# A change to a kernel

A Trainium2 kernel in raw Bass. Each change is traced through the code before it is run; then its result is given, and at the end why.

## The inputs

The reference program's inputs, by name, type and shape:

~~~text
x: float32 [4, 512, 512]
ctx_512: float32 [4, 512, 128]
mask_SxS2_bk1: bool [512, 512]
mask_BxS2_bf0: bool [4, 512]
L0_xattn_Wq: float32 [128, 128]
L0_xattn_bq: float32 [128]
L0_xattn_Wk: float32 [128, 128]
L0_xattn_bk: float32 [128]
L0_ffn_router_w: float32 [512, 8]
L0_ffn_gate_up_w: float32 [8, 512, 512]
L0_ffn_down_w: float32 [8, 256, 512]
L0_ffn_shared_gate_w: float32 [512, 256]
L0_ffn_shared_up_w: float32 [512, 256]
L0_ffn_shared_down_w: float32 [256, 512]
~~~

## The kernel

This version passes the check below. Parts that the changes do not touch are left out, as marked.

~~~python
import numpy as np
import concourse.bass as bass
from concourse import mybir
from contextlib import ExitStack
P = 128
B, S, D, H = 4, 512, 512, 128
T = B * S
TILES = T // P
RT = S // P
# ... lines 10 to 16 stand in the diff
SCALING = float(H) ** -0.5
BIG = 3e38
MASKED = -1e30
# ... lines 20 to 27 stand in the diff
    out_t = out.rearrange("(t p) d -> t p d", p=P)
    xn_dram = nc.dram_tensor("xn_rows", (T, D), f32, kind="Internal").ap()
    xn_t = xn_dram.rearrange("(t p) d -> t p d", p=P)
    stack = ExitStack()
    with stack:
        def sb(name, shape, dt=f32):
            return stack.enter_context(nc.sbuf_tensor(name, shape, dt))
        def sem(name):
# ... lines 36 to 67 stand in the diff
        mv2 = sb("mv2", [P, SLOTS, 2])
        ve1 = sb("ve1", [P, SLOTS])
        ve2 = sb("ve2", [P, SLOTS])
        rstd1 = sb("rstd1", [P, SLOTS])
        rstd2 = sb("rstd2", [P, SLOTS])
# ... lines 73 to 87 stand in the diff
        jscatter = sb("jscatter", [P, ROUTED], i32)
        gidx = sb("gidx", [P, SLOTS, 1], i32)
        sidx = sb("sidx", [P, SLOTS, 1], i32)
        NG = ROUTED + 1
        spare = [0]
        def old(name_, shape):
            n = int(np.prod(shape[1:]))
            at, spare[0] = spare[0], spare[0] + n
            letters = "abc"[:len(shape) - 1]
# ... lines 97 to 130 stand in the diff
        hole = sb("hole", [P, ROUTED])
        jf = sb("jf", [P, ROUTED])
        bank = [stack.enter_context(nc.psum_tensor(f"bank{i}", [P, 512], f32)) for i in range(8)]
        ps_score = bank[0:2]
        ps_xnT = bank[2:4]
        ps_logit = bank[4]
# ... lines 137 to 152 stand in the diff
        wT_ps, wT_ready, ctxT_ps, ctxT_ready, proj_ps, proj_ready = (
            sem("wT_ps"), sem("wT_ready"), sem("ctxT_ps"), sem("ctxT_ready"), sem("proj_ps"), sem("proj_ready"))
        bq_ready = sem("bq_ready")
        q_ready, score_ps, xstat, bn1_s, bn2_s, ve1_s, ve2_s = (
            sem("q_ready"), sem("score_ps"), sem("xstat"), sem("bn1_s"), sem("bn2_s"), sem("ve1_s"), sem("ve2_s"))
        rstd1_s, rstd2_s, pen_s, raw_s, max_s, nbias_s, exp_s, rinv_s, x2_s, mv2_s, xn_s = (
# ... lines 159 to 167 stand in the diff
        consts_s, prob_s, G_s, R_s, OB_s = sem("consts_s"), sem("prob_s"), sem("G_s"), sem("R_s"), sem("OB_s")
        rsum_s, rsraw_s = sem("rsum_s"), sem("rsraw_s")
        gidx_s, sidx_s = sem("gidx_s"), sem("sidx_s")
        pool_step, dve_step = sem("pool_step"), sem("dve_step")
        first_table = sem("first_table")
        block = stack.enter_context(nc.Block())
        def shift(q, r, by):
            return q + (r + by) // SLOTS, (r + by) % SLOTS
        def before(engine, value):
            if not isinstance(value, int):
                value = engine.snap(engine.to_reg(value))
                engine.wait_ge(c_pool, 1)
            return value
        def num(q, r):
            return SLOTS * q + r
# ... lines 183 to 201 stand in the diff
                sp.dma_start(out_t[t], x2[:, r, :]).then_inc(st_x2[r], 16)
                if not last:
# ... lines 204 to 214 stand in the diff
                    sp.wait_ge(st_x2[r], 16 * B)
                else:
                    sp.wait_ge(y_s, n - SLOTS + 1)
                    sp.wait_ge(jxT_ps, n - SLOTS + 1)
                sp.wait_ge(st_xn[r], 16 * B)
                sp.dma_start(xg[:, r, :], xn_t[n]).then_inc(ld_xg[r], 16)
                sp.dma_start(x2[:, r, :], out_t[n]).then_inc(ld_x2[r], 16)
            def shared_store(q, r):
                n = num(q, r)
                sp.wait_ge(y_s, n + 1)
# ... lines 225 to 236 stand in the diff
            def then(ins):
                steps[0] += 1
                ins.then_inc(pool_step, 1)
# ... lines 240 to 244 left out
            g.memset(ones[:], 1.0)
            g.memset(mhalf[:], -0.5).then_inc(c_pool, 1)
# ... lines 247 to 256 stand in the diff
            pool.wait_ge(pen_ready0, 2)
            def penalty(q, r):
                if not (isinstance(q, int) and q == 0):
                    pool.wait_ge(max_s, before(pool, num(q, r) - SLOTS + 1))
                g.tensor_tensor(pen[:, r, :], mask_pen[:, r, :], kpad_pen[:, q, :], ALU.add).then_inc(pen_s, 1)
            def inv_std(q, r, stat_s, mv, ve, ve_s, rstd, rstd_s):
                t = num(q, r)
                pool.wait_ge(stat_s, before(pool, t + 1))
# ... lines 265 to 270 stand in the diff
                    inv_std(nq, nr, xstat, mv1, ve1, ve1_s, rstd1, rstd1_s)
                    penalty(nq, nr)
# ... lines 273 to 280 stand in the diff
            with pool.Fori(1, B - 1) as b:
                for r in range(RT):
# ... lines 283 to 292 left out
            iota(idx8, [[0, TILES], [-1, E]], E, 0).then_inc(first_table, 1)
            iota(k128, [[0, E], [P, TILES]], 0, 0)
            iota(a128[:], [[P, NG]], 1, 0)
            iota(tok1[:], [[0, K], [P, TILES]], 1, 1)
            iota(iota1[:], [[1, P]], 1, 0)
            iota(pidx[:], [[0, 1]], T + 1, 1)
# ... lines 299 to 306 stand in the diff
                                 ALU.mult))
            g.tensor_tensor(R[:, :, 0], R[:, :, 0],
                            tok1[:].rearrange("p k t -> p (k t)").unsqueeze(2).to_broadcast([P, K * TILES, ROUTED]),
                            ALU.mult).then_inc(R_s, 1)
            pool.wait_ge(table_s, 1)
            def gather(q, r):
                n = num(q, r)
                pool.wait_ge(jxT_ps, before(pool, n - SLOTS + 1))
                g.tensor_copy(gidx[:, r, :], jgather[:, bass.ds(n - TILES, 1)]).then_inc(gidx_s, 1)
                pool.wait_ge(gidx_s, before(pool, n - TILES + 1))
                g.indirect_dma_start(
                    out=xg[:, r, :], out_offset=None, in_=xn_dram,
                    in_offset=bass.IndirectOffsetOnAxis(ap=gidx[:, r, :], axis=0),
                    bounds_check=T - 1).then_inc(gt_xg[r], 16)
            def scatter(q, r, after_scatter=True):
                n = num(q, r)
                g.tensor_copy(sidx[:, r, :], jscatter[:, bass.ds(n - TILES, 1)]).then_inc(sidx_s, 1)
                pool.wait_ge(sidx_s, before(pool, n - TILES + 1))
                pool.wait_ge(y_s, before(pool, n + 1))
                if after_scatter:
                    pq, pr = shift(q, r, -1)
                    pool.wait_ge(add_y[pr], before(pool, 16 * (pq - J0 + 1)))
                g.indirect_dma_start(
                    out=out, out_offset=bass.IndirectOffsetOnAxis(ap=sidx[:, r, :], axis=0),
                    in_=y[:, r, :], in_offset=None, bounds_check=T + P - 1, compute_op=ALU.add).then_inc(add_y[r], 16)
            for r in range(SLOTS):
                gather(J0, r)
            for r in range(SLOTS):
                pool.wait_ge(st_y[r], 16 * J0)
# ... lines 336 to 350 left out
            for r in range(SLOTS):
                pool.wait_ge(add_y[r], 16 * (QL + (1 if r < ROUTED % SLOTS else 0)))
        @block.scalar
        def _(act):
            a = nc.scalar
            act.dma_start(mask_in[:], mask.rearrange("(r p) s -> p r s", p=P)).then_inc(ld_mask, 16)
            act.dma_start(kpad_in[:].rearrange("p b s -> p (b s)"),
                          kpad.rearrange("b s -> (b s)").partition_broadcast(P)).then_inc(ld_mask, 16)
            act.wait_ge(ld_small, 64)
            a.mul(bqk[:, 0:1], bqk[:, 0:1], SCALING).then_inc(bq_ready, 1)
            act.wait_ge(wT_ps, 1)
            a.copy(wqkT[:].rearrange("p w o -> p (w o)"), ps_proj[0][:, 0:2 * H]).then_inc(wT_ready, 1)
            act.wait_ge(bq_ready, 1)
            for b in range(B):
                act.wait_ge(ctxT_ps, b + 1)
                a.copy(ctxT[:, b % 2, :], ps_ctxT[:]).then_inc(ctxT_ready, 1)
# ... lines 367 to 370 left out
            def q_copy(q, r):
# ... lines 372 to 374 left out
                a.copy(q_tile[:, r, :], qT[:, bass.ds(P * t, P)]).then_inc(q_ready, 1)
            def expo(q, r):
                t = num(q, r)
                act.wait_ge(nbias_s, t + 1)
                a.activation(sc[:, r, :], sc[:, r, :], ACT.Exp, bias=nbias[:, r:r + 1], scale=rstd1[:, r:r + 1],
                             accum_out=rowsum[:, r:r + 1]).then_inc(exp_s, 1)
            def xnT_copy(q, r):
# ... lines 382 to 387 stand in the diff
                if not early(tq):
# ... lines 389 to 398 stand in the diff
                for d in range(RT):
                    step(*shift(b, LAG, d))
            for t in range(TILES - LAG, TILES):
                step(t // RT, t % RT, drop_q=True)
            xnT_copy(B - 1, RT - 2)
# ... lines 404 to 490 stand in the diff
                if not (isinstance(q, int) and q == 0):
                    dve.wait_ge(st_xn[r], 16 * q)
                    dve.wait_ge(xnT_ps, t - SLOTS + 1)
# ... lines 494 to 509 stand in the diff
                for d in range(RT):
# ... lines 511 to 518 stand in the diff
                steps[0] += 1
                ins.then_inc(dve_step, 1)
# ... lines 521 to 523 left out
            def choose():
                dve.wait_ge(first_table, 1)
                dve.wait_ge(lg_s, 1)
                src = lg[:]
                for k in range(K):
# ... lines 529 to 533 left out
                    if k == 0:
                        then(v.scalar_tensor_tensor(lg2, oh[:, 0], -BIG, lg[:], ALU.mult, ALU.add))
                        src = lg2
                v.tensor_scalar(top[:], top[:], -88.0, BIG, ALU.max, ALU.min).then_inc(top_s, 1)
                v.tensor_tensor(ohs[:], oh[:, 0], oh[:, 1], ALU.add).then_inc(oh_s, 1)
            def count():
# ... lines 540 to 543 left out
                v.reciprocal(prob[:], prob[:]).then_inc(prob_s, 1)
# ... lines 545 to 566 left out
            def job_of_choice():
                then(v.tensor_tensor(G, wide(slots, [P, K * TILES, NG]),
                                     a128[:].unsqueeze(1).to_broadcast([P, K * TILES, NG]), ALU.is_ge))
                v.tensor_reduce(acol[:], G[:, :, 1:NG], X, ALU.add).then_inc(G_s, 1)
                dve.wait_ge(G_s, 1)
                then(v.scalar_tensor_tensor(bcol[:], acol[:], -float(P), slots, ALU.mult, ALU.add))
            def row_of_choice(half):
                c0, c1 = half * TILES, (half + 1) * TILES
                v.tensor_tensor(OB[:, c0:c1], iota1[:].unsqueeze(1).to_broadcast([P, TILES, P]),
                                wide(bcol[:, c0:c1], [P, TILES, P]), ALU.is_equal).then_inc(OB_s, 1)
            def job_experts():
                then(v.tensor_scalar(ntile[:, 0], ntile[:, 3], float(P), 1.0, ALU.mult, ALU.add))
# ... lines 579 to 585 stand in the diff
                v.tensor_scalar(jgather[:], amap[:, 0], -1.0, 0.0, ALU.add, ALU.max)
# ... lines 587 to 605 stand in the diff
                if isinstance(q, int) and 0 < q <= J0:
                    dve.wait_ge(st_y[r], 16 * q)
                elif not isinstance(q, int) or q > J0:
                    dve.wait_ge(add_y[r], 16 * (q - J0))
                if shared:
                    dve.wait_ge(ld_x2[r], 16 * (q + 1))
# ... lines 612 to 624 stand in the diff
            count()
            job_step(0, 3, shared=True)
# ... lines 627 to 630 left out
            row_of_choice(0)
            job_step(1, 2, shared=True)
# ... lines 633 to 657 stand in the diff
            tn = nc.tensor
            pe.wait_ge(c_pool, 1)
            pe.wait_ge(ld_small, 64)
            for w in range(2):
                last = tn.transpose(ps_proj[0][:, w * H:(w + 1) * H], wqk[:, w, :], ident[:])
            last.then_inc(wT_ps, 1)
            pe.wait_ge(ld_ctx, 16)
            for b in range(B):
                if b:
                    pe.wait_ge(ctxT_ready, b)
                for r in range(RT):
                    last = tn.transpose(ps_ctxT[:, r * P:(r + 1) * P], ctx_in[:, b * RT + r, :], ident[:])
                last.then_inc(ctxT_ps, 1)
# ... lines 671 to 673 left out
                for w in range(2):
                    if b:
                        pe.wait_ge(proj_ready, 2 * b - 1 + w)
                    tn.matmul(ps_proj[w][:], wqkT[:, w, :], ctxT[:, b % 2, :], start=True, stop=True).then_inc(proj_ps, 1)
            pe.wait_ge(proj_ready, 2 * B)
            pe.wait_ge(ld_rw, 16)
            def scores(q, r):
                t = num(q, r)
                pe.wait_ge(q_ready, t + 1)
                if not (isinstance(q, int) and num(q, r) < 2):
                    pe.wait_ge(raw_s, t - 1)
                tn.matmul(ps_score[r % 2][:], q_tile[:, r, :], kT[:, bass.ds(S * q, S)], start=True,
                          stop=True).then_inc(score_ps, 1)
            def xn_transpose(q, r):
# ... lines 688 to 691 left out
                for k in range(KC):
                    last = tn.transpose(ps_xnT[r % 2][:, k * P:(k + 1) * P], xn[:, r, k * P:(k + 1) * P], ident[:])
                last.then_inc(xnT_ps, 1)
            def logits(q, r):
                t = num(q, r)
                pe.wait_ge(xnT_ready, t + 1)
                for k in range(KC):
                    last = tn.matmul(ps_logit[:, bass.ds(E * t, E)], xT[:, r % 2, k, :], rw[:, k, :],
                                     start=(k == 0), stop=(k == KC - 1))
                last.then_inc(logit_ps, 1)
            def step(q, r, last=False):
                if not last:
                    scores(*shift(q, r, 1))
                pq, pr = shift(q, r, -2)
# ... lines 706 to 719 left out
            def x_transpose(q, r):
                n = num(q, r)
                if isinstance(q, int) and q < J0:
# ... lines 723 to 760 stand in the diff
                if not early(pq):
                    h_transpose(pq, pr)
                gate_up(q, r)
                if not last:
                    x_transpose(*shift(q, r, 1))
                if not early(pq):
                    down(pq, pr)
# ... lines 768 to 774 stand in the diff
            pe.wait_ge(oh_s, 1)
            tn.matmul(ps_rank[:, 0:TILES * E], triangle[:], ohs[:].rearrange("p t e -> p (t e)"), start=True, stop=True)
# ... lines 777 to 782 left out
            for i in range(K * TILES):
                last = tn.matmul(ps_map[:, 0:2 * ROUTED], OB[:, i, :], R[:, i].rearrange("p a j -> p (a j)"),
                                 start=(i == 0), stop=(i == K * TILES - 1))
            last.then_inc(map_ps, 1)
# ... lines 787 to 794 stand in the diff
                    job_step(q, r)
            for r in range(JOBS % SLOTS):
# ... lines 797 to 800 left out
        'L0_xattn_bk', 'L0_ffn_router_w', 'L0_ffn_gate_up_w', 'L0_ffn_down_w', 'L0_ffn_shared_gate_w',
        'L0_ffn_shared_up_w', 'L0_ffn_shared_down_w']
# ... lines 803 to 809 stand in the diff
        arrays[f"in_{name}"] = a
        args.append(nc.dram_tensor(f"in_{name}", a.shape, mybir.dt.from_np(a.dtype), kind="ExternalInput").ap())
# ... lines 812 to 815 left out
~~~

## The check

Each version is built for the chip and then run in the instruction-level simulator with its race detector on. The run must end, and the outputs must be finite and agree with the reference within bounds. A version can fail by a data race, a semaphore race, a deadlock, NaN or inf, wrong values, a read of memory that it has not written, or a refusal by the build. The simulator fills memory that was never written with NaN and refuses most reads of bytes that still belong to an earlier tile.

## Change 1, to the kernel above

~~~diff
--- before.py
+++ after.py
@@ -10,7 +10,9 @@
 KC = D // P
 E, K, I = 8, 2, 256
 IC = I // P
-SHARED = E
+SHARED = 0
+LATE = E // 2 + 2
+CH = 2
 ROUTED = (K * T + E * (P - 1)) // P
 JOBS = TILES + ROUTED
 EPS = 1e-5
@@ -20,8 +22,10 @@
 LAG = 2
 HEAD = RT + LAG
 LOOP_END = B - 1
+SCRATCH = 2048
 SLOTS = 4
 def build(nc, x, ctx, mask, kpad, wq, bq, wk, bk, router_w, gate_up_w, down_w, sg_w, su_w, sd_w, out):
+    f32r = mybir.dt.float32r
     f32, bf16, i32, u8 = mybir.dt.float32, mybir.dt.bfloat16, mybir.dt.int32, mybir.dt.uint8
     ALU, ACT, X = mybir.AluOpType, mybir.ActivationFunctionType, mybir.AxisListType.X
     x_t = x.rearrange("b (r p) d -> (b r) p d", p=P)
@@ -36,32 +40,53 @@
             return stack.enter_context(nc.semaphore(name))
         def sems(name, n=SLOTS):
             return [sem(f"{name}{i}") for i in range(n)]
-        gu = sb("gu", [P, E + 1, KC, 2 * I])
-        dn = sb("dn", [P, E + 1, IC, D])
+        LN = E + 1 - LATE
+        under = ExitStack()
+        def u(name, shape, dt=f32):
+            return under.enter_context(nc.sbuf_tensor(name, shape, dt))
+        u("gu_hi_head", [P, LATE, KC, 2 * I])
+        qkT = u("qkT", [P, 2 * T])
+        ctx_in = u("ctx_in", [P, TILES, H])
+        u("dn_hi_head", [P, LATE, IC, D])
+        ctxT = u("ctxT", [P, 2, S])
+        mask_in = u("mask_in", [P, RT, S], u8)
+        kpad_in = u("kpad_in", [P, B, S], u8)
+        q_tile = u("q_tile", [P, SLOTS, P])
+        u("dn_hi_rest", [P, LN * IC * D - 2 * S - (RT + B) * S // 4 - SLOTS * P])
+        u("gu_lo_head", [P, LATE, KC, 2 * I], bf16)
+        pens = u("pens", [P, RT + B + SLOTS, S], bf16)
+        u("dn_lo_head", [P, LATE, IC, D], bf16)
+        wqk = u("wqk", [P, 2, H])
+        wqkT = u("wqkT", [P, 2, H])
+        oh = u("oh", [P, K, TILES, E])
+        ohs = u("ohs", [P, TILES, E])
+        triangle = u("triangle", [P, P])
+        iota1 = u("iota1", [P, P])
+        u("dn_lo_rest", [P, LN * IC * D - 8 * H - 2 * K * TILES * E - 2 * TILES * E - 4 * P], bf16)
+        xT = u("xT", [P, 2, KC, P])
+        xn = u("xn", [P, SLOTS, D])
+        under.close()
+        gu_hi = sb("gu_hi", [P, E + 1, KC, 2 * I], f32r)
+        dn_hi = sb("dn_hi", [P, E + 1, IC, D], f32r)
+        gu_lo = sb("gu_lo", [P, E + 1, KC, 2 * I], bf16)
+        dn_lo = sb("dn_lo", [P, E + 1, IC, D], bf16)
+        x_hi = sb("x_hi", [P, 2, KC, P], f32r)
+        x_lo = sb("x_lo", [P, 2, KC, P], f32r)
+        h_lo = sb("h_lo", [P, 2, IC, P], f32r)
+        x_bf = sb("x_bf", [P, 2, KC, P], bf16)
+        mask_pen = pens[:, 0:RT]
+        kpad_pen = pens[:, RT:RT + B]
+        pen = pens[:, RT + B:]
+        qT = qkT[:, 0:T]
+        kT = qkT[:, T:2 * T]
+        stage = sb("stage", [P, 3, CH, D])
         rw = sb("rw", [P, KC, E])
-        wqk = sb("wqk", [P, 2, H])
-        wqkT = sb("wqkT", [P, 2, H])
         bqk = sb("bqk", [P, 2])
         ident = sb("ident", [P, P])
         ones = sb("ones", [P, P])
-        triangle = sb("triangle", [P, P])
-        ctx_all = sb("ctx_all", [P, TILES * H + 2 * S])
-        ctx_in = ctx_all[:, 0:TILES * H].rearrange("p (t h) -> p t h", h=H)
-        ctxT = ctx_all[:, TILES * H:].rearrange("p (a s) -> p a s", a=2)
-        qkT = sb("qkT", [P, 2 * T])
-        qT = qkT[:, 0:T]
-        kT = qkT[:, T:2 * T]
-        q_tile = sb("q_tile", [P, SLOTS, P])
-        mask_in = sb("mask_in", [P, RT, S], u8)
-        kpad_in = sb("kpad_in", [P, B, S], u8)
-        pens = sb("pens", [P, RT + B + SLOTS, S], bf16)
-        mask_pen = pens[:, 0:RT]
-        kpad_pen = pens[:, RT:RT + B]
-        pen = pens[:, RT + B:]
         xin = sb("xin", [P, SLOTS, D])
         sc = sb("sc", [P, SLOTS, S])
         x2 = sb("x2", [P, SLOTS, D])
-        xn = sb("xn", [P, SLOTS, D])
         bn1 = sb("bn1", [P, SLOTS, 6])
         mv1 = sb("mv1", [P, SLOTS, 2])
         bn2 = sb("bn2", [P, SLOTS, 6])
@@ -73,15 +98,13 @@
         rowmax = sb("rowmax", [P, SLOTS])
         nbias = sb("nbias", [P, SLOTS])
         rowsum = sb("rowsum", [P, SLOTS])
-        rsraw = sb("rsraw", [P, SLOTS])
         rinv = sb("rinv", [P, SLOTS])
         mhalf = sb("mhalf", [P, 1])
         xg = sc
-        xT = sb("xT", [P, 2, KC, P])
-        sg = sb("sg", [P, 2, I])
+        y = xin
         h = sb("h", [P, 2, I])
-        hT = sb("hT", [P, 2, IC, P])
-        y = xin
+        h_hi = sb("h_hi", [P, 2, IC, P], f32r)
+        h_bf = sb("h_bf", [P, 2, IC, P], bf16)
         jprob = sb("jprob", [P, JOBS])
         jexpert = sb("jexpert", [P, JOBS], i32)
         jgather = sb("jgather", [P, ROUTED], i32)
@@ -97,34 +120,32 @@
             return pens[:].rearrange("p r s -> p (r s)").bitcast(f32)[:, at:at + n].rearrange(
                 f"p ({' '.join(letters)}) -> p {' '.join(letters)}", **dict(zip(letters[1:], shape[2:])))
         G = old("G", [P, K * TILES, NG])
-        lg = sb("lg", [P, TILES, E])
         eq = old("eq", [P, TILES, E])
         key = old("key", [P, TILES, E])
         lg2 = old("lg2", [P, TILES, E])
-        oh = sb("oh", [P, K, TILES, E])
-        ohs = sb("ohs", [P, TILES, E])
+        idx8 = old("idx8", [P, TILES, E])
+        rank = old("rank", [P, 2, TILES, E])
+        cum = old("cum", [P, 2, TILES, E])
+        k128 = old("k128", [P, E, TILES])
+        cmp = old("cmp", [P, E, TILES])
+        place = old("place", [P, TILES, E])
+        ecmp = old("ecmp", [P, ROUTED, E])
+        lg = sb("lg", [P, TILES, E])
         top = sb("top", [P, K, TILES])
         best = sb("best", [P, TILES])
         prob = sb("prob", [P, K, TILES])
         pexp = sb("pexp", [P, K, TILES])
-        idx8 = old("idx8", [P, TILES, E])
-        rank = old("rank", [P, 2, TILES, E])
-        cum = old("cum", [P, 2, TILES, E])
         cnt = sb("cnt", [P, E])
-        k128 = old("k128", [P, E, TILES])
-        cmp = old("cmp", [P, E, TILES])
         ntile = sb("ntile", [P, 4, E])
-        place = old("place", [P, TILES, E])
         slot1 = sb("slot1", [P, K, TILES])
         base = sb("base", [P, E])
         a128 = sb("a128", [P, NG])
-        R = ctx_all[:, 0:K * TILES * 2 * ROUTED].rearrange("p (c m a) -> p c m a", m=2, a=ROUTED)
         acol = sb("acol", [P, K * TILES])
         bcol = sb("bcol", [P, K * TILES])
         tok1 = sb("tok1", [P, K, TILES])
-        iota1 = sb("iota1", [P, P])
         OB = qkT[:].rearrange("p (c j) -> p c j", j=P)
-        ecmp = sb("ecmp", [P, ROUTED, E])
+        R = stage[:].rearrange("p s c d -> p (s c d)")[:, 0:K * TILES * 2 * ROUTED].rearrange(
+            "p (c m a) -> p c m a", m=2, a=ROUTED)
         efl = sb("efl", [P, ROUTED])
         amap = sb("amap", [P, 2, ROUTED])
         pidx = sb("pidx", [P, 1])
@@ -137,16 +158,18 @@
         ps_ctxT = bank[7]
         ps_proj = bank[5:7]
         ps_g = bank[0:2]
-        ps_xT = bank[2]
+        ps_xT = [bank[2], bank[7]]
         ps_hT = bank[3]
         ps_y = bank[5:7]
         ps_rank = bank[4]
-        ps_map = bank[7]
-        ld_ctx, ld_small, ld_mask, ld_rw, ld_ws, ld_w = sem("ld_ctx"), sem("ld_small"), sem("ld_mask"), sem("ld_rw"), sem("ld_ws"), sem("ld_w")
+        ps_map = bank[4]
+        ld_ctx, ld_small, ld_mask, ld_rw = sem("ld_ctx"), sem("ld_small"), sem("ld_mask"), sem("ld_rw")
         ld_x, st_x2, st_xn = sems("ld_x"), sems("st_x2"), sems("st_xn")
         ld_xg, ld_x2, st_y = sems("ld_xg"), sems("ld_x2"), sems("st_y")
         gt_xg, add_y = sems("gt_xg"), sems("add_y")
         st_trash = sem("st_trash")
+        ld_st = sems("ld_st", 3)
+        hi_s, lo_s = sem("hi_s"), sem("lo_s")
         c_pool = sem("c_pool")
         c_zero = sem("c_zero")
         pen_ready0 = sem("pen_ready0")
@@ -159,9 +182,9 @@
             sem("rstd1_s"), sem("rstd2_s"), sem("pen_s"), sem("raw_s"), sem("max_s"), sem("nbias_s"), sem("exp_s"),
             sem("rinv_s"), sem("x2_s"), sem("mv2_s"), sem("xn_s"))
         xnT_ps, xnT_ready, logit_ps = sem("xnT_ps"), sem("xnT_ready"), sem("logit_ps")
-        jxT_ps, jxT_s, g_ps, silu_s, h_s, hT_ps, hT_s, y_ps, y_s = (
-            sem("jxT_ps"), sem("jxT_s"), sem("g_ps"), sem("silu_s"), sem("h_s"), sem("hT_ps"), sem("hT_s"),
-            sem("y_ps"), sem("y_s"))
+        jxT_ps, xhi_s, xbf_s, xlo_s, g_ps, silu_s, h_s, hT_ps, hhi_s, hbf_s, hlo_s, y_ps, y_s = (
+            sem("jxT_ps"), sem("xhi_s"), sem("xbf_s"), sem("xlo_s"), sem("g_ps"), sem("silu_s"), sem("h_s"),
+            sem("hT_ps"), sem("hhi_s"), sem("hbf_s"), sem("hlo_s"), sem("y_ps"), sem("y_s"))
         lg_s, top_s, pexp_s, oh_s, rank_ps, rank_s, map_ps, map_s, table_s = (
             sem("lg_s"), sem("top_s"), sem("pexp_s"), sem("oh_s"), sem("rank_ps"), sem("rank_s"),
             sem("map_ps"), sem("map_s"), sem("table_s"))
@@ -183,19 +206,37 @@
         J0 = TILES // SLOTS
         def early(q):
             return isinstance(q, int) and q < 0
+        def third(pair, place, i):
+            return pair[0][:, place, CH * i:CH * (i + 1), :] if i < 2 else pair[1][:, place]
+        gu_src = gate_up_w.rearrange("e (k p) f -> e p k f", p=P)
+        dn_src = down_w.rearrange("e (k p) d -> e p k d", p=P)
+        def chunk_number(expert, i):
+            return 3 * (expert + 1) + i
+        def stage_weights(engine, expert, i):
+            c = chunk_number(expert, i)
+            engine.wait_ge(hi_s, c - 2)
+            engine.wait_ge(lo_s, c - 2)
+            src = gu_src[expert, :, CH * i:CH * (i + 1), :] if i < 2 else dn_src[expert]
+            for a in range(CH):
+                engine.dma_start(stage[:, i, a, :], src[:, a, :]).then_inc(ld_st[i], 16)
         @block.sync
         def _(sp):
             sp.dma_start(wqk[:, 0, :], wq).then_inc(ld_small, 16)
             sp.dma_start(wqk[:, 1, :], wk).then_inc(ld_small, 16)
             sp.dma_start(bqk[:, 0:1], bq.rearrange("(p o) -> p o", o=1)).then_inc(ld_small, 16)
             sp.dma_start(bqk[:, 1:2], bk.rearrange("(p o) -> p o", o=1)).then_inc(ld_small, 16)
-            sp.dma_start(ctx_in, ctx.rearrange("b (r p) h -> p (b r) h", p=P)).then_inc(ld_ctx, 16)
+            sp.dma_start(ctx_in[:], ctx.rearrange("b (r p) h -> p (b r) h", p=P)).then_inc(ld_ctx, 16)
             for r in range(SLOTS):
                 sp.dma_start(xin[:, r, :], x_t[r]).then_inc(ld_x[r], 16)
             sp.dma_start(rw[:], router_w.rearrange("(k p) e -> p k e", p=P)).then_inc(ld_rw, 16)
-            sp.dma_start(gu[:, SHARED, :, 0:I], sg_w.rearrange("(k p) f -> p k f", p=P)).then_inc(ld_ws, 16)
-            sp.dma_start(gu[:, SHARED, :, I:2 * I], su_w.rearrange("(k p) f -> p k f", p=P)).then_inc(ld_ws, 16)
-            sp.dma_start(dn[:, SHARED], sd_w.rearrange("(k p) d -> p k d", p=P)).then_inc(ld_ws, 16)
+            for i in range(2):
+                for half, w in enumerate((sg_w, su_w)):
+                    sp.dma_start(stage[:, i, :, half * I:(half + 1) * I],
+                                 w.rearrange("(k p) f -> p k f", p=P)[:, CH * i:CH * (i + 1), :]).then_inc(ld_st[i], 16)
+            sp.dma_start(stage[:, 2, 0, :], sd_w.rearrange("(k p) d -> p k d", p=P)[:, 0, :]).then_inc(ld_st[2], 16)
+            sp.dma_start(stage[:, 2, 1, :], sd_w.rearrange("(k p) d -> p k d", p=P)[:, 1, :]).then_inc(ld_st[2], 16)
+            def weights(expert, i):
+                stage_weights(sp, expert, i)
             def attention_io(q, r, last=False):
                 t = num(q, r)
                 sp.wait_ge(x2_s, t + 1)
@@ -204,11 +245,17 @@
                     sp.dma_start(xin[:, r, :], x_t[t + SLOTS]).then_inc(ld_x[r], 16)
                 sp.wait_ge(xn_s, t + 1)
                 sp.dma_start(xn_t[t], xn[:, r, :]).then_inc(st_xn[r], 16)
+            for i in range(3):
+                weights(0, i)
             with sp.Fori(0, B - 1) as b:
                 for r in range(RT):
                     attention_io(b, r)
+                    if r < 3:
+                        weights(b + 1, r)
             for r in range(RT):
                 attention_io(B - 1, r, last=True)
+                if r < 3:
+                    weights(B, r)
             def shared_load(q, r):
                 n = num(q, r)
                 if isinstance(q, int) and q == 0:
@@ -225,12 +272,12 @@
                 sp.dma_start(out_t[n], y[:, r, :]).then_inc(st_y[r], 16)
             for r in range(SLOTS):
                 shared_load(0, r)
-            with sp.Fori(0, TILES // SLOTS - 1) as q:
+            with sp.Fori(0, J0 - 1) as q:
                 for r in range(SLOTS):
                     shared_store(q, r)
                     shared_load(q + 1, r)
             for r in range(SLOTS):
-                shared_store(TILES // SLOTS - 1, r)
+                shared_store(J0 - 1, r)
         @block.gpsimd
         def _(pool):
             steps = [0]
@@ -247,10 +294,6 @@
             zeros = xT[:].rearrange("p s k t -> p (s k t)")[:, 0:D]
             then(g.memset(zeros, 0.0))
             g.dma_start(out_t[TILES], zeros).then_inc(st_trash, 16)
-            for e in range(E):
-                act_w = gate_up_w[e].rearrange("(k p) f -> p k f", p=P)
-                g.dma_start(gu[:, e], act_w).then_inc(ld_w, 16)
-                g.dma_start(dn[:, e], down_w[e].rearrange("(k p) d -> p k d", p=P)).then_inc(ld_w, 16)
             pool.wait_ge(ld_mask, 32)
             g.tensor_scalar(mask_pen, mask_in[:], MASKED, None, ALU.mult).then_inc(pen_ready0, 1)
             g.tensor_scalar(kpad_pen, kpad_in[:], MASKED, None, ALU.mult).then_inc(pen_ready0, 1)
@@ -265,6 +308,10 @@
                 g.tensor_scalar(ve[:, r:r + 1], mv[:, r, 1:2], EPS, None, ALU.add).then_inc(ve_s, 1)
                 pool.wait_ge(ve_s, before(pool, t + 1))
                 g.tensor_tensor(rstd[:, r:r + 1], ve[:, r:r + 1], mhalf[:], ALU.pow).then_inc(rstd_s, 1)
+            def low_part(place, i, c):
+                pool.wait_ge(hi_s, before(pool, c + 1))
+                g.tensor_tensor(third((gu_lo, dn_lo), place, i), stage[:, i],
+                                third((gu_hi, dn_hi), place, i).bitcast(f32), ALU.subtract).then_inc(lo_s, 1)
             def step(q, r, first=False, last=False):
                 if not last:
                     nq, nr = shift(q, r, 1)
@@ -273,8 +320,12 @@
                 if not first:
                     pq, pr = shift(q, r, -1)
                     inv_std(pq, pr, mv2_s, mv2, ve2, ve2_s, rstd2, rstd2_s)
+                if r < 3:
+                    low_part(q + 1, r, chunk_number(q, r))
             inv_std(0, 0, xstat, mv1, ve1, ve1_s, rstd1, rstd1_s)
             penalty(0, 0)
+            for i in range(3):
+                low_part(SHARED, i, i)
             step(0, 0, first=True)
             for r in range(1, RT):
                 step(0, r)
@@ -299,8 +350,11 @@
             then(g.memset(triangle[:], 1.0))
             g.affine_select(out=triangle[:], in_=triangle[:], compare_op=ALU.is_gt, fill=0.0, base=0,
                             pattern=[[1, P]], channel_multiplier=-1).then_inc(consts_s, 1)
+            for i in range(3):
+                low_part(B + 1, i, chunk_number(B, i))
             pool.wait_ge(G_s, 1)
             pool.wait_ge(prob_s, 1)
+            pool.wait_ge(lo_s, chunk_number(B, 2) + 1)
             then(g.tensor_tensor(R[:, :, 0], G[:, :, 0:ROUTED], G[:, :, 1:NG], ALU.subtract))
             then(g.tensor_tensor(R[:, :, 1], R[:, :, 0],
                                  prob[:].rearrange("p k t -> p (k t)").unsqueeze(2).to_broadcast([P, K * TILES, ROUTED]),
@@ -382,6 +436,9 @@
                 t = num(q, r)
                 act.wait_ge(xnT_ps, t + 1)
                 a.copy(xT[:, r % 2].rearrange("p k t -> p (k t)"), ps_xnT[r % 2][:]).then_inc(xnT_ready, 1)
+            def high_part(place, i, c, visit):
+                act.wait_ge(ld_st[i], 32 * (visit + 1))
+                a.copy(third((gu_hi, dn_hi), place, i), stage[:, i]).then_inc(hi_s, 1)
             def step(q, r, drop_q=False):
                 expo(q, r)
                 tq, tr = shift(q, r, -2)
@@ -389,10 +446,14 @@
                     xnT_copy(tq, tr)
                 if not drop_q:
                     q_copy(*shift(q, r, 2))
+                if r < 3:
+                    high_part(q + 1, r, chunk_number(q, r), q + 1)
             act.wait_ge(proj_ready, 2 * B)
             act.wait_ge(st_trash, 16)
             q_copy(0, 0)
             q_copy(0, 1)
+            for i in range(3):
+                high_part(SHARED, i, i, 0)
             for t in range(HEAD):
                 step(t // RT, t % RT)
             with act.Fori(1, LOOP_END) as b:
@@ -404,87 +465,114 @@
             xnT_copy(B - 1, RT - 1)
             act.wait_ge(logit_ps, TILES)
             a.copy(lg[:].rearrange("p t e -> p (t e)"), ps_logit[:, 0:TILES * E]).then_inc(lg_s, 1)
-            def jxT_copy(q, r):
+            def x_high(q, r):
                 n = num(q, r)
                 act.wait_ge(jxT_ps, n + 1)
-                a.copy(xT[:, r % 2].rearrange("p k t -> p (k t)"), ps_xT[:]).then_inc(jxT_s, 1)
+                if not (isinstance(q, int) and n < 2):
+                    act.wait_ge(g_ps, n - 1)
+                bank_ = ps_xT[r % 2][:].rearrange("p (k t) -> p k t", k=KC)
+                a.copy(x_hi[:, r % 2], bank_).then_inc(xhi_s, 1)
+                a.copy(x_bf[:, r % 2], bank_).then_inc(xbf_s, 1)
+            def h_high(q, r):
+                n = num(q, r)
+                act.wait_ge(hT_ps, n + 1)
+                if not (isinstance(q, int) and n < 2):
+                    act.wait_ge(y_ps, n - 1)
+                bank_ = ps_hT[:, 0:I].rearrange("p (c t) -> p c t", c=IC)
+                a.copy(h_hi[:, r % 2], bank_).then_inc(hhi_s, 1)
+                a.copy(h_bf[:, r % 2], bank_).then_inc(hbf_s, 1)
             def silu(q, r):
                 n = num(q, r)
                 act.wait_ge(g_ps, n + 1)
-                a.activation(sg[:, r % 2, :], ps_g[r % 2][:, 0:I], ACT.Silu,
+                if not (isinstance(q, int) and n < 2):
+                    act.wait_ge(hT_ps, n - 1)
+                a.activation(h[:, r % 2, :], ps_g[r % 2][:, 0:I], ACT.Silu,
                              scale=jprob[:, bass.ds(n, 1)]).then_inc(silu_s, 1)
             def job_step(q, r, last=False):
+                pq, pr = shift(q, r, -1)
+                if not early(pq):
+                    h_high(pq, pr)
                 silu(q, r)
                 if not last:
-                    jxT_copy(*shift(q, r, 1))
+                    x_high(*shift(q, r, 1))
             act.wait_ge(first_table, 1)
-            jxT_copy(0, 0)
+            for r in range(SLOTS):
+                act.wait_ge(st_xn[r], 16 * B)
+            act.wait_ge(logit_ps, TILES)
+            x_high(0, 0)
             act.wait_ge(top_s, 1)
             a.activation(pexp[:], top[:], ACT.Exp, scale=-1.0).then_inc(pexp_s, 1)
-            job_step(0, 0)
-            job_step(0, 1)
+            for n in range(2):
+                job_step(0, n)
+                high_part(B + 1, n, chunk_number(B, n), B + 1)
+            high_part(B + 1, 2, chunk_number(B, 2), B + 1)
             act.wait_ge(rank_ps, 1)
             a.copy(rank.rearrange("p a t e -> p (a t e)"), ps_rank[:, 0:2 * TILES * E]).then_inc(rank_s, 1)
-            job_step(0, 2)
-            job_step(0, 3)
-            for r in range(SLOTS):
-                job_step(1, r)
-            job_step(2, 0)
-            job_step(2, 1)
+            for n in range(2, 10):
+                job_step(n // SLOTS, n % SLOTS)
             act.wait_ge(map_ps, 1)
             a.copy(amap[:].rearrange("p a j -> p (a j)"), ps_map[:, 0:2 * ROUTED]).then_inc(map_s, 1)
-            job_step(2, 2)
-            job_step(2, 3)
-            for r in range(SLOTS):
-                job_step(3, r)
-            act.wait_ge(table_s, 1)
+            for i in range(3):
+                stage_weights(act, B + 1, i)
+            for n in range(10, TILES):
+                if n == TILES - 1:
+                    act.wait_ge(table_s, 1)
+                job_step(n // SLOTS, n % SLOTS)
+                for c in range(2 * (n - 10), min(2 * (n - 10) + 2, 3 * LN)):
+                    e, i = B + 1 + c // 3, c % 3
+                    high_part(e + 1, i, chunk_number(e, i), e + 1)
+                for c in range(2 * (n - 10) + 3, min(2 * (n - 10) + 5, 3 * LN)):
+                    stage_weights(act, B + 1 + c // 3, c % 3)
             QF = JOBS // SLOTS
-            with act.Fori(TILES // SLOTS, QF) as q:
+            with act.Fori(J0, QF) as q:
                 for r in range(SLOTS):
                     job_step(q, r)
             for r in range(JOBS % SLOTS):
                 job_step(QF, r, last=(r == JOBS % SLOTS - 1))
+            h_high(QF, JOBS % SLOTS - 1)
         @block.vector
         def _(dve):
             v = nc.vector
-            def stats(q, r, src, arrived, arrived_at, bn, bn_s, mv, mv_s):
-                t = num(q, r)
-                dve.wait_ge(arrived, arrived_at)
-                v.bn_stats(bn[:, r, :], src[:, r, :]).then_inc(bn_s, 1)
-                dve.wait_ge(bn_s, before(dve, t + 1))
+            def x_stats(q, r):
+                dve.wait_ge(ld_x[r], 16 * (q + 1))
+                v.bn_stats(bn1[:, r, :], xin[:, r, :]).then_inc(bn1_s, 1)
+            def x2_stats(q, r):
+                dve.wait_ge(x2_s, num(q, r) + 1)
+                v.bn_stats(bn2[:, r, :], x2[:, r, :]).then_inc(bn2_s, 1)
+            def aggregate(q, r, bn, bn_s, mv, mv_s):
+                dve.wait_ge(bn_s, before(dve, num(q, r) + 1))
                 v.bn_aggr(mv[:, r, :], bn[:, r, :]).then_inc(mv_s, 1)
-            def x_stats(q, r):
-                stats(q, r, xin, ld_x[r], 16 * (q + 1), bn1, bn1_s, mv1, xstat)
-            def scores(q, r):
+            def raw_scores(q, r):
                 t = num(q, r)
                 dve.wait_ge(score_ps, t + 1)
                 dve.wait_ge(xstat, t + 1)
                 v.scalar_tensor_tensor(sc[:, r, :], xin[:, r, :], mv1[:, r, 0:1], ps_score[r % 2][:],
                                        ALU.subtract, ALU.mult).then_inc(raw_s, 1)
+            def mask_and_max(q, r):
+                t = num(q, r)
                 dve.wait_ge(raw_s, before(dve, t + 1))
                 dve.wait_ge(pen_s, before(dve, t + 1))
                 v.tensor_tensor_reduce(out=sc[:, r, :], in0=sc[:, r, :], in1=pen[:, r, :], scale=1.0, scalar=-BIG,
                                        op0=ALU.add, op1=ALU.max, accum_out=rowmax[:, r:r + 1]).then_inc(max_s, 1)
+            def neg_max(q, r):
+                t = num(q, r)
                 dve.wait_ge(max_s, t + 1)
                 dve.wait_ge(rstd1_s, t + 1)
                 v.scalar_tensor_tensor(nbias[:, r:r + 1], rowmax[:, r:r + 1], -1.0, rstd1[:, r:r + 1],
                                        ALU.mult, ALU.mult).then_inc(nbias_s, 1)
-            def residual(q, r):
-                t = num(q, r)
-                dve.wait_ge(exp_s, t + 1)
+            def kept_sum(q, r):
+                dve.wait_ge(exp_s, num(q, r) + 1)
                 v.scalar_tensor_tensor(rowsum[:, r:r + 1], rowmax[:, r:r + 1], MASKED / 2, rowsum[:, r:r + 1],
                                        ALU.is_gt, ALU.mult).then_inc(rsum_s, 1)
-                dve.wait_ge(rsum_s, t + 1)
-                v.reciprocal(rsraw[:, r:r + 1], rowsum[:, r:r + 1]).then_inc(rsraw_s, 1)
-                dve.wait_ge(rsraw_s, t + 1)
-                v.scalar_tensor_tensor(rinv[:, r:r + 1], rowmax[:, r:r + 1], MASKED / 2, rsraw[:, r:r + 1],
-                                       ALU.is_gt, ALU.mult).then_inc(rinv_s, 1)
-                dve.wait_ge(rinv_s, t + 1)
+            def inv_sum(q, r):
+                dve.wait_ge(rsum_s, num(q, r) + 1)
+                v.reciprocal(rinv[:, r:r + 1], rowsum[:, r:r + 1]).then_inc(rinv_s, 1)
+            def residual(q, r):
+                dve.wait_ge(rinv_s, num(q, r) + 1)
                 if not (isinstance(q, int) and q == 0):
                     dve.wait_ge(st_x2[r], 16 * q)
                 v.scalar_tensor_tensor(x2[:, r, :], sc[:, r, :], rinv[:, r:r + 1], xin[:, r, :],
                                        ALU.mult, ALU.add).then_inc(x2_s, 1)
-                stats(q, r, x2, x2_s, t + 1, bn2, bn2_s, mv2, mv2_s)
             def normal(q, r):
                 t = num(q, r)
                 dve.wait_ge(rstd2_s, t + 1)
@@ -494,16 +582,29 @@
                 v.tensor_scalar(xn[:, r, :], x2[:, r, :], mv2[:, r, 0:1], rstd2[:, r:r + 1],
                                 ALU.subtract, ALU.mult).then_inc(xn_s, 1)
             def step(q, r, last=False):
+                one, two = shift(q, r, -1), shift(q, r, -2)
+                lag1, lag2 = not early(one[0]), not early(two[0])
+                raw_scores(q, r)
+                if lag1:
+                    kept_sum(*one)
+                mask_and_max(q, r)
+                if lag1:
+                    inv_sum(*one)
+                neg_max(q, r)
+                if lag1:
+                    residual(*one)
                 if not last:
                     x_stats(*shift(q, r, 1))
-                scores(q, r)
-                pq, pr = shift(q, r, -1)
-                if not early(pq):
-                    residual(pq, pr)
-                pq, pr = shift(q, r, -2)
-                if not early(pq):
-                    normal(pq, pr)
+                if lag1:
+                    x2_stats(*one)
+                if not last:
+                    aggregate(*shift(q, r, 1), bn1, bn1_s, mv1, xstat)
+                if lag2:
+                    normal(*two)
+                if lag1:
+                    aggregate(*one, bn2, bn2_s, mv2, mv2_s)
             x_stats(0, 0)
+            aggregate(0, 0, bn1, bn1_s, mv1, xstat)
             for t in range(HEAD):
                 step(t // RT, t % RT)
             with dve.Fori(1, LOOP_END) as b:
@@ -511,8 +612,12 @@
                     step(*shift(b, LAG, d))
             for t in range(TILES - LAG, TILES):
                 step(t // RT, t % RT, last=(t == TILES - 1))
+            kept_sum(B - 1, RT - 1)
+            inv_sum(B - 1, RT - 1)
             residual(B - 1, RT - 1)
             normal(B - 1, RT - 2)
+            x2_stats(B - 1, RT - 1)
+            aggregate(B - 1, RT - 1, bn2, bn2_s, mv2, mv2_s)
             normal(B - 1, RT - 1)
             steps = [0]
             def then(ins):
@@ -579,7 +684,7 @@
                 then(v.tensor_tensor(ecmp[:], wide(a128[:, 0:ROUTED], [P, ROUTED, E]),
                                      ntile[:, 0].unsqueeze(1).to_broadcast([P, ROUTED, E]), ALU.is_ge))
                 then(v.tensor_reduce(efl[:], ecmp[:], X, ALU.add))
-                v.tensor_scalar(jexpert[:, TILES:JOBS], efl[:], float(E - 1), None, ALU.min)
+                v.tensor_scalar(jexpert[:, TILES:JOBS], efl[:], float(E - 1), 1.0, ALU.min, ALU.add)
             def tables():
                 dve.wait_ge(map_s, 1)
                 then(v.tensor_scalar(hole[:], amap[:, 0], 0.0, None, ALU.is_equal))
@@ -587,19 +692,31 @@
                 then(v.scalar_tensor_tensor(jf[:], hole[:], pidx[:], amap[:, 0], ALU.mult, ALU.add))
                 v.tensor_copy(jprob[:, TILES:JOBS], amap[:, 1])
                 v.tensor_scalar(jscatter[:], jf[:], -1.0, None, ALU.add).then_inc(table_s, 1)
-            def hT_copy(q, r):
-                n = num(q, r)
-                dve.wait_ge(hT_ps, n + 1)
-                if n is not None and not (isinstance(q, int) and num(q, r) < 2):
+            def h_low(q, r):
+                n = num(q, r)
+                dve.wait_ge(hbf_s, n + 1)
+                if not (isinstance(q, int) and n < 2):
                     dve.wait_ge(y_ps, n - 1)
-                v.tensor_copy(hT[:, r % 2].rearrange("p c t -> p (c t)"), ps_hT[:, 0:I]).then_inc(hT_s, 1)
+                v.tensor_tensor(h_lo[:, r % 2], ps_hT[:, 0:I].rearrange("p (c t) -> p c t", c=IC),
+                                h_hi[:, r % 2].bitcast(f32), ALU.subtract).then_inc(hlo_s, 1)
+            def x_low(q, r):
+                n = num(q, r)
+                dve.wait_ge(xbf_s, n + 1)
+                if not (isinstance(q, int) and n < 2):
+                    dve.wait_ge(g_ps, n - 1)
+                v.tensor_tensor(x_lo[:, r % 2], ps_xT[r % 2][:].rearrange("p (k t) -> p k t", k=KC),
+                                x_hi[:, r % 2].bitcast(f32), ALU.subtract).then_inc(xlo_s, 1)
+            def low_part(expert, i):
+                dve.wait_ge(hi_s, chunk_number(expert, i) + 1)
+                v.tensor_tensor(third((gu_lo, dn_lo), expert + 1, i), stage[:, i],
+                                third((gu_hi, dn_hi), expert + 1, i).bitcast(f32), ALU.subtract).then_inc(lo_s, 1)
             def gated(q, r):
                 n = num(q, r)
+                if isinstance(q, int) and n == TILES:
+                    dve.wait_ge(table_s, 1)
                 dve.wait_ge(silu_s, n + 1)
-                if not (isinstance(q, int) and num(q, r) < 2):
-                    dve.wait_ge(hT_ps, n - 1)
                 v.scalar_tensor_tensor(h[:, r % 2, :], ps_g[r % 2][:, I:2 * I], jprob[:, bass.ds(n, 1)],
-                                       sg[:, r % 2, :], ALU.mult, ALU.mult).then_inc(h_s, 1)
+                                       h[:, r % 2, :], ALU.mult, ALU.mult).then_inc(h_s, 1)
             def y_out(q, r, shared):
                 n = num(q, r)
                 dve.wait_ge(y_ps, n + 1)
@@ -612,13 +729,18 @@
                     v.tensor_tensor(y[:, r, :], ps_y[r % 2][:], x2[:, r, :], ALU.add).then_inc(y_s, 1)
                 else:
                     v.tensor_copy(y[:, r, :], ps_y[r % 2][:]).then_inc(y_s, 1)
-            def job_step(q, r, shared=False):
+            def job_step(q, r, shared=False, last=False):
                 pq, pr = shift(q, r, -1)
                 if not early(pq):
-                    hT_copy(pq, pr)
+                    h_low(pq, pr)
                 gated(q, r)
+                if not last:
+                    x_low(*shift(q, r, 1))
                 if not early(pq):
                     y_out(pq, pr, shared)
+            for r in range(SLOTS):
+                dve.wait_ge(st_xn[r], 16 * B)
+            x_low(0, 0)
             choose()
             for r in range(3):
                 job_step(0, r, shared=True)
@@ -633,25 +755,24 @@
             row_of_choice(1)
             job_step(1, 3, shared=True)
             job_experts()
-            job_step(2, 0, shared=True)
-            job_step(2, 1, shared=True)
-            job_step(2, 2, shared=True)
+            for n in range(8, 11):
+                job_step(n // SLOTS, n % SLOTS, shared=True)
             tables()
-            job_step(2, 3, shared=True)
-            for r in range(SLOTS):
-                job_step(3, r, shared=True)
+            for n in range(11, TILES + 1):
+                c0 = 2 * (n - 11)
+                for c in range(c0, min(c0 + 2, 3 * LN)):
+                    low_part(B + 1 + c // 3, c % 3)
+                job_step(n // SLOTS, n % SLOTS, shared=True)
             QF = JOBS // SLOTS
-            dve.wait_ge(table_s, 1)
-            job_step(TILES // SLOTS, 0, shared=True)
             for r in range(1, SLOTS):
-                job_step(TILES // SLOTS, r)
-            with dve.Fori(TILES // SLOTS + 1, QF) as q:
+                job_step(J0, r)
+            with dve.Fori(J0 + 1, QF) as q:
                 for r in range(SLOTS):
                     job_step(q, r)
             for r in range(JOBS % SLOTS):
-                job_step(QF, r)
+                job_step(QF, r, last=(r == JOBS % SLOTS - 1))
             lq, lr = QF, JOBS % SLOTS - 1
-            hT_copy(lq, lr)
+            h_low(lq, lr)
             y_out(lq, lr, False)
         @block.tensor
         def _(pe):
@@ -723,38 +844,53 @@
                     pe.wait_ge(ld_xg[r], 16 * (q + 1))
                 else:
                     pe.wait_ge(gt_xg[r], 16 * (q - J0 + 1))
-                if not (isinstance(q, int) and num(q, r) == 0):
-                    pe.wait_ge(jxT_s, n)
+                if not (isinstance(q, int) and num(q, r) < 2):
+                    pe.wait_ge(xlo_s, n - 1)
                 for k in range(KC):
-                    last = tn.transpose(ps_xT[:, k * P:(k + 1) * P], xg[:, r, k * P:(k + 1) * P], ident[:])
+                    last = tn.transpose(ps_xT[r % 2][:, k * P:(k + 1) * P], xg[:, r, k * P:(k + 1) * P], ident[:])
                 last.then_inc(jxT_ps, 1)
             def expert(n):
                 return pe.value_load(jexpert[0:1, bass.ds(n, 1)], min_val=0, max_val=E)
             def gate_up(q, r):
                 n = num(q, r)
                 e = expert(n)
-                pe.wait_ge(jxT_s, n + 1)
+                pe.wait_ge(xhi_s, n + 1)
                 if not (isinstance(q, int) and num(q, r) < 2):
                     pe.wait_ge(h_s, n - 1)
                 for k in range(KC):
-                    last = tn.matmul(ps_g[r % 2][:], xT[:, r % 2, k, :], gu[:, e, k, :], start=(k == 0), stop=(k == KC - 1))
+                    tn.matmul(ps_g[r % 2][:], x_hi[:, r % 2, k, :], gu_hi[:, e, k, :], start=(k == 0), stop=False)
+                pe.wait_ge(xbf_s, n + 1)
+                for k in range(KC):
+                    tn.matmul(ps_g[r % 2][:], x_bf[:, r % 2, k, :], gu_lo[:, e, k, :], start=False, stop=False)
+                pe.wait_ge(xlo_s, n + 1)
+                for k in range(KC):
+                    last = tn.matmul(ps_g[r % 2][:], x_lo[:, r % 2, k, :], gu_hi[:, e, k, :], start=False,
+                                     stop=(k == KC - 1))
                 last.then_inc(g_ps, 1)
             def h_transpose(q, r):
                 n = num(q, r)
                 pe.wait_ge(h_s, n + 1)
                 if not (isinstance(q, int) and num(q, r) == 0):
-                    pe.wait_ge(hT_s, n)
+                    pe.wait_ge(hlo_s, n)
+                    pe.wait_ge(hbf_s, n)
                 for c in range(IC):
                     last = tn.transpose(ps_hT[:, c * P:(c + 1) * P], h[:, r % 2, c * P:(c + 1) * P], ident[:])
                 last.then_inc(hT_ps, 1)
             def down(q, r):
                 n = num(q, r)
                 e = expert(n)
-                pe.wait_ge(hT_s, n + 1)
+                pe.wait_ge(hhi_s, n + 1)
                 if not (isinstance(q, int) and num(q, r) < 2):
                     pe.wait_ge(y_s, n - 1)
                 for c in range(IC):
-                    last = tn.matmul(ps_y[r % 2][:], hT[:, r % 2, c, :], dn[:, e, c, :], start=(c == 0), stop=(c == IC - 1))
+                    tn.matmul(ps_y[r % 2][:], h_hi[:, r % 2, c, :], dn_hi[:, e, c, :], start=(c == 0), stop=False)
+                pe.wait_ge(hbf_s, n + 1)
+                for c in range(IC):
+                    tn.matmul(ps_y[r % 2][:], h_bf[:, r % 2, c, :], dn_lo[:, e, c, :], start=False, stop=False)
+                pe.wait_ge(hlo_s, n + 1)
+                for c in range(IC):
+                    last = tn.matmul(ps_y[r % 2][:], h_lo[:, r % 2, c, :], dn_hi[:, e, c, :], start=False,
+                                     stop=(c == IC - 1))
                 last.then_inc(y_ps, 1)
             def job_step(q, r, last=False):
                 pq, pr = shift(q, r, -1)
@@ -768,7 +904,7 @@
             pe.wait_ge(first_table, 1)
             pe.wait_ge(raw_s, TILES)
             x_transpose(0, 0)
-            pe.wait_ge(ld_ws, 16 * 3)
+            pe.wait_ge(lo_s, 3)
             job_step(0, 0)
             job_step(0, 1)
             pe.wait_ge(consts_s, 1)
@@ -787,8 +923,8 @@
             for n in range(10, TILES):
                 if n == TILES - 1:
                     pe.wait_ge(table_s, 1)
-                    pe.wait_ge(ld_w, 16 * 2 * E)
                 job_step(n // SLOTS, n % SLOTS)
+            pe.wait_ge(lo_s, 3 * (E + 1))
             QF = JOBS // SLOTS
             with pe.Fori(TILES // SLOTS, QF) as q:
                 for r in range(SLOTS):
@@ -803,7 +939,7 @@
 def kernel(**inputs):
     import concourse.bacc as _bacc
     from concourse.bass_utils import run_bass_kernel_spmd as _run
-    nc = _bacc.Bacc("TRN2", target_bir_lowering=False, num_devices=1)
+    nc = _bacc.Bacc("TRN2", target_bir_lowering=False, num_devices=1, dynamic_dma_scratch_size=SCRATCH)
     arrays, args = {}, []
     for name in _INS:
         a = np.ascontiguousarray(inputs[name])
~~~

### Trace

1. The diff, in order.
 - Constants: SHARED 8→0, LATE=6, CH=2, SCRATCH=2048.
 - SBUF: a closed stack `under` holds old buffers below `gu_hi`, `dn_hi`, `gu_lo`, `dn_lo`, `x_hi`, `x_lo`, `h_lo`, `x_bf`. New `stage`, `h_hi`, `h_bf`. `sg` and `rsraw` are gone, `ecmp` is in `pens`, R is in `stage`.
 - PSUM: `ps_xT` in banks 2 and 7, `ps_map` in 4.
 - Semaphores: `ld_st`, `hi_s`, `lo_s`, and split x/h semaphores.
 - Sync stages chunks, scalar rounds them, Pool and later Vector take the low part.
 - Vector attention is reordered. Matmuls become three products. The `+1` enters `jexpert`.

2. Overlay bytes.
 - `gu_hi` 73728 = head 49152 + qkT 16384 + ctx_in 8192.
 - `dn_hi` 36864 = 24576 + ctxT 4096 + masks 4096 + q_tile 2048 + rest 2048.
 - `gu_lo` 36864 = 24576 + pens 12288.
 - `dn_lo` 18432 = 12288 + 4608 of small buffers + rest 1536.
 - xT 4096 = x_hi. xn 8192 = x_lo 4096 + h_lo 2048 + x_bf 2048.

 All boundaries agree, so only places 6, 7, 8 overlie older data.

3. Space. Weights 165888, x/h parts 12288, stage 12288, xin/sc/x2 24576, ident/ones 1024, h/h_hi/h_bf 5120, rw 128: 221312. Small statistics are about 410, job tables about 780, routing about 2600, giving about 225110. The Trainium skill gives 224 KiB active, 229376 bytes. Less the 2048 scratch that leaves 227328. About 2.2 KB remains, and even padding some forty small tensors to 32 bytes stays inside. In `pens`, `old` sums G 1280 + eq/key/lg2 384 + idx8 128 + rank/cum 512 + k128/cmp/place 384 + ecmp 312 = 3000 words of 3072. R is 32·2·39 = 2496 words of stage's 3072.

4. Staging counts. Each chunk uses two DMAs, +32, and `high_part` waits `32 * (visit + 1)`: only full counts. Chunk c waits for hi_s and lo_s at c-2, hence chunk c-3 finished in both. For c=3 that is 1. Sync covers experts 0..4, chunks 3..17. Scalar does chunks 0..2, then steps with r<3 yield 3..14, then `high_part(B + 1, ...)` 15..17. Pool does the same 18. Orders match.

5. Can attention deadlock? Pool step t does rstd1(t+1), rstd2(t-1), then waits for scalar's chunk of step t. Scalar's step t needs nbias(t), hence rstd1(t) from Pool step t-1, and xn(t-2), whose rstd2 came from Pool step t-1. Sync stages `b + 1` after attention_io(b, r), which needs only xn of four tiles back from the consumer. The first weights(0, i) wait on the shared chunks, which scalar rounds before step 0. No cycle.

6. Vector reordering. Step t runs raw(t), kept_sum(t-1), max(t), inv_sum(t-1), neg_max(t), residual(t-1), stats(t+1), x2 stats(t-1), aggregate(t+1), normal(t-2), aggregate(t-1). Each same-engine read has its semaphore (raw_s, max_s, rsum_s, rinv_s, x2_s, bn1_s, bn2_s, xstat, and rstd2_s for mv2). At t=15 the tail gives kept_sum(15), inv_sum, residual, normal(14), then stats and normal(15). normal(14) needs rstd2_s 15, from Pool after aggregate(14). Met.

7. Does dropping the second mask of rinv create inf? A fully masked row gets rowsum 0 and reciprocal inf. The old line multiplied that inf by 0, already NaN. So the passing check cannot hold such a row in a way that the old text handled and this one does not.

8. Job buffers. x_high(n) waits g_ps n-1; gate_up(n-2) waited for xlo_s n-1, so Vector's reads of x_hi are over. h_high(n) waits y_ps n-1, which implies hlo_s n-1. The bank of ps_xT is read by scalar twice, then Vector after xbf_s, and PE rewrites it after xlo_s n-1. ps_hT follows the same order with hlo_s and hbf_s. No two engines meet in a bank. `silu` into h waits hT_ps n-1, and `gated` follows silu_s, so the removed hT_ps wait is covered.

9. First x parts overlie xT and xn. Scalar waits for st_xn 64 on all slots and logit_ps 16. Vector's x_low waits st_xn and xbf_s 1, so it inherits logit_ps: PE's transposes of xn are done. Closed.

10. Pipeline order. PE step n: h_transpose(n-1), gate_up(n), x_transpose(n+1), down(n-1). Scalar: h_high(n-1), silu(n), x_high(n+1). Vector: h_low(n-1), gated(n), x_low(n+1), y_out(n-1). Each wait points to an earlier item. The end: JOBS=55, QF=13, r 0..2, then h_high(13,2) and h_low(13,2). Complete.

11. Late chunks. After map_ps scalar stages 18..20, needing lo_s 16..18. n=10: rounds 18, 19, then stages 21, 22, waiting lo_s 19, 20 from Vector before its job 11; of scalar, Vector's job 10 needs only h_high(9), silu(10) and x_high(11), already issued. n=11: rounds 20, 21, stages 23, 24. n=12: rounds 22, 23, stages 25, 26, needing lo_s 24, Vector's second chunk before job 13. n=13: 24, 25. n=14: 26. Vector: 11..14 two each, 15 one: 27 = `3 * (E + 1)`. No cycle.

12. Late overwrites. OB, in gu_hi 6 and 7, is read by the map matmuls, and scalar waited map_ps. G in gu_lo 6 was read by Pool before R_s, before map_ps, before tables(). triangle and ohs precede rank_ps. mask_in, q_tile and ctxT were finished in attention. R is written after lo_s 18 and overwritten after map_ps. ps_map in bank 4 follows scalar's rank copy through rank_s and G_s.

13. lo_s has two incrementers: Pool to 18, Vector from 19. Vector needs hi_s 19, issued after map_ps, itself after Pool's lo_s 18. Ordered.

14. Indices and operands. efl capped at 7, plus 1, gives places 1..8; shared is 0, if the left-out fill of jexpert's first 16 entries uses SHARED. The f32r operands are all written as f32r by scalar or Vector; each matmul pair is f32r·f32r or bf16·bf16, and one `start` per group opens the accumulation. Pool operands are all SBUF. The three terms omit only lo·lo, a tiny error.

15. Forecast. No printed line leads to a failure. The riskiest new access is Vector's and scalar's writing of places 6..8 over OB, G and pens, closed by `act.wait_ge(map_ps, 1)` and Vector's wait on hi_s. Remaining risk lies in the tight space, the 2048-byte scratch and the buffers used after `under.close()`. A pass is expected.

Verdict before the run: it passes the check (chance of passing: 77 in 100).

### Result

The version passed the check.

## Why change 1 passed

A near version deadlocked:

~~~text
DeadlockException: Deadlock detected!
simulate(): machine quiescent with 8 timeline(s) still parked — deadlock:
  Core 0: ACT waits for SP, SP waits for DVE, DVE waits for ACT.
  The program has branches, so an instruction said to be still to come may never run.
  Core 0: ACT is stuck at I-1430 (TensorCopy, kernel.py:446): ld_st0 (Sem137) is 224 and must be >= 256. SP I-345 (DMACopy, kernel.py:237) would add 16, but comes 5 instructions after I-336, where SP is stuck; 3 more instructions would add to it.
[cut]
~~~

From that version to this one (the hunks that bear on the fault; one other is left out):

~~~diff
--- before.py
+++ after.py
@@ -213,4 +213,11 @@
         def chunk_number(expert, i):
             return 3 * (expert + 1) + i
+        def stage_weights(engine, expert, i):
+            c = chunk_number(expert, i)
+            engine.wait_ge(hi_s, c - 2)
+            engine.wait_ge(lo_s, c - 2)
+            src = gu_src[expert, :, CH * i:CH * (i + 1), :] if i < 2 else dn_src[expert]
+            for a in range(CH):
+                engine.dma_start(stage[:, i, a, :], src[:, a, :]).then_inc(ld_st[i], 16)
         @block.sync
         def _(sp):
@@ -271,16 +273,9 @@
             for r in range(SLOTS):
                 shared_load(0, r)
-            for q in range(J0 - 1):
+            with sp.Fori(0, J0 - 1) as q:
                 for r in range(SLOTS):
                     shared_store(q, r)
                     shared_load(q + 1, r)
-                    if q == J0 - 2 and r in (1, 3):
-                        sp.wait_ge(map_ps, 1)
-                        for i in range(3):
-                            weights(B + (r + 1) // 2, i)
-            shared_store(J0 - 1, 0)
-            for i in range(3):
-                weights(E - 1, i)
-            for r in range(1, SLOTS):
+            for r in range(SLOTS):
                 shared_store(J0 - 1, r)
         @block.gpsimd
@@ -518,4 +513,6 @@
             act.wait_ge(map_ps, 1)
             a.copy(amap[:].rearrange("p a j -> p (a j)"), ps_map[:, 0:2 * ROUTED]).then_inc(map_s, 1)
+            for i in range(3):
+                stage_weights(act, B + 1, i)
             for n in range(10, TILES):
                 if n == TILES - 1:
@@ -525,4 +522,6 @@
                     e, i = B + 1 + c // 3, c % 3
                     high_part(e + 1, i, chunk_number(e, i), e + 1)
+                for c in range(2 * (n - 10) + 3, min(2 * (n - 10) + 5, 3 * LN)):
+                    stage_weights(act, B + 1 + c // 3, c % 3)
             QF = JOBS // SLOTS
             with act.Fori(J0, QF) as q:
~~~

The easiest place to break is the refill of `stage` for experts 5, 6 and 7. These chunks, 18 to 26, pass through its three buffers while the job pipeline runs.

In the near version sync loads them between output stores. `weights(B + (r + 1) // 2, i)` at r=3 is expert 6, and it follows `shared_store(2, 3)`, which waits for `y_s` 12. y_out(11) stands in Vector's job 12, and before that job Vector takes chunk 21 and waits for `hi_s` 22. Scalar takes chunk 21 right after job 11, needing `ld_st0` 32·8 = 256. That gives ACT→SP→DVE→ACT, as the message says. It prints 224 against 256. That SP's I-336 is tied to the `y_s` 12 wait is likely, since no wait is named.

Here scalar issues those loads itself: `stage_weights(act, B + 1, i)` after `map_ps`, then `range(2 * (n - 10) + 3, ...)` after each pair of roundings. Chunk 21 is issued at n=10 and needs only `hi_s` and `lo_s` 19. Vector gives `lo_s` 19 before job 11, depending on nothing later of scalar. No output store stands between a chunk and its load.

The deciding rule comes from the code: a load must not queue behind a wait that its own consumer can satisfy only after it has taken that load's chunk. Waiting on `map_ps` also keeps R, which lies in `stage`, and OB from early overwrite.

The trace in hindsight. The forecast was right. Step 11 decided it: it walks scalar's loads and Vector's low parts for n=10 to 15, and its waits and the total of 27 recount correctly.

Step 12 has one false phrase, "G in gu_lo 6". G takes 1280·4 = 5120 bytes and one place of `gu_lo` takes 4096, so G also reaches into place 7. Its ordering argument still holds, because Vector writes both places only after `tables()`.

Step 7 guessed that the reciprocal of 0 is inf; the result shows only that the tested rows pass. Step 14 rested on the left-out fill of `jexpert`, and step 12 on left-out waits before the map matmuls. Step 14 is also inexact where it says that the three terms omit only lo·lo: the second product takes `x_bf` or `h_bf` with `gu_lo` or `dn_lo`, all stored as bf16, so the rounding of those operands is a further error, which the check tolerated. The result settles the space doubt of step 3 for this build. Nothing was run on a chip.

To carry over. When buffer refills are moved among an in-order engine's other work, follow every wait queued ahead of each load and check that none needs an instruction the load's own consumer issues later.
